# A change to a kernel

A Trainium2 kernel in raw Bass. Each change is traced through the code before it is run; then its result is given, and at the end why.

## The inputs

From the reference program:

~~~python
kernel_name = 'mk_xattn_seq_d2_seqx_r8_78e5ef'
~~~

The reference program's inputs, by name, type and shape:

~~~text
x: float32 [8, 256, 256]
ctx_2048: float32 [8, 1601, 256]
mask_Bx1xSxS2_ff0: float32 [8, 1, 256, 1601]
L0_xattn_Wq: float32 [256, 256]
L0_xattn_bq: float32 [256]
L0_xattn_Wk: float32 [256, 64]
L0_xattn_bk: float32 [64]
L0_xattn_Wv: float32 [256, 64]
L0_xattn_bv: float32 [64]
L0_xattn_Wo: float32 [256, 256]
L0_xattn_bo: float32 [256]
L0_xattn_gamma: float32 [256]
L0_xattn_beta: float32 [256]
L1_xattn_ln1_w: float32 [256]
L1_xattn_ln1_b: float32 [256]
L1_xattn_ln2_w: float32 [256]
L1_xattn_ln2_b: float32 [256]
L1_xattn_maa_x: float32 [256]
L1_xattn_maa_w1: float32 [256, 160]
L1_xattn_maa_w2: float32 [5, 32, 256]
L1_xattn_maa_stack: float32 [1, 5, 256]
L1_xattn_time_decay: float32 [256]
L1_xattn_td_w1: float32 [256, 64]
L1_xattn_td_w2: float32 [64, 256]
L1_xattn_u: float32 [32, 8, 1]
L1_xattn_Wr: float32 [256, 256]
L1_xattn_Wk: float32 [256, 256]
L1_xattn_Wv: float32 [256, 256]
L1_xattn_Wg: float32 [256, 256]
L1_xattn_Wo: float32 [256, 256]
L1_xattn_gn_w: float32 [256]
L1_xattn_gn_b: float32 [256]
L1_xattn_ffn_maa_k: float32 [256]
L1_xattn_ffn_maa_r: float32 [256]
L1_xattn_Wfk: float32 [256, 256]
L1_xattn_Wfr: float32 [256, 256]
L1_xattn_Wfv: float32 [256, 256]
~~~

## The kernel

This version passes the check below. Parts that the changes do not touch are left out, as marked.

~~~python
from contextlib import ExitStack
from math import prod
import concourse.bass as bass
from concourse import mybir
F32, BF16, I32 = mybir.dt.float32, mybir.dt.bfloat16, mybir.dt.int32
ACT, ALU, AX = mybir.ActivationFunctionType, mybir.AluOpType, mybir.AxisListType
P = 128
B, L, S, E = 8, 256, 1601, 256
NH, KV, HD = 32, 8, 8
G = NH // KV
EC, LC = E // P, L // P
NC = -(-S // P)
WIDTH = [min(P, S - P * c) for c in range(NC)]
NK = 4
PIECE = [(0, 401), (401, 400), (801, 400), (1201, 400)]
SCALE = float(HD) ** -0.5
# ... lines 17 to 22 stand in the diff
HEADROOM, LEAST = 45.0, 1e-30
GQ = 2
GROUPS = 2 * GQ
# ... lines 26 to 31 stand in the diff
T = TB * L
TC = T // P
NPAIR = B // TB
CHANNEL_VECTORS = ["bq", "ln1_w", "ln1_b", "ln2_w", "ln2_b", "maa_x", "s0", "s1", "s2", "s3", "s4",
                   "time_decay", "u", "gn_w", "gn_b", "ffn_maa_k", "ffn_maa_r"]
MIX_ORDER = [2, 1, 0, 3, 4]
# ... lines 38 to 44 stand in the diff
A_ROUNDS = [31, 32, 33, 34]
B_ROUNDS = [9, 10, 11, 12]
class Signal:
    def __init__(self, ctx, nc, name, per=1):
        self.sem, self.per = ctx.enter_context(nc.semaphore(name)), per
    def at(self, turn, k=None):
        return turn * self.per + (self.per if k is None else k)
# ... lines 52 to 66 left out
def build(nc, dram, out):
    ctx = ExitStack()
    with ctx:
        def sb(name, shape, dt=F32):
# ... lines 71 to 78 stand in the diff
        heads_up = sb("heads_up", [P, 32])
        heads_turned = sb("heads_turned", [P, 16])
        same = sb("same", [P, HD, 16])
        block = sb("block", [P, HD, 16])
        ones = sb("ones", [P, 1])
        w_kv = sb("w_kv", [P, EC, P])
        b_kv = sb("b_kv", [P, 1])
        w_q = sb("w_q", [P, EC, E])
        w_o = sb("w_o", [P, EC, E])
        chan = sb("chan", [P, len(CHANNEL_VECTORS), EC])
# ... lines 89 to 95 left out
        wsq = {n: sb("w_" + n, [P, EC, E]) for n in SQUARE_WEIGHTS}
# ... lines 97 to 100 left out
        ctx_t = sb("ctx_t", [P, EC, S])
        x_t = sb("x_t", [P, EC, L])
        kv32 = sb("kv32", [P, S])
        k_parts = sb("k_parts", [64, 3, S], BF16)
        k_rest = sb("k_rest", [64, S])
        q32 = sb("q32", [P, EC, L])
        q_parts = sb("q_parts", [P, 3, EC, L], BF16)
# ... lines 108 to 110 left out
        k_stack = [sb(f"k_stack{g}", [P, 2, S], BF16) for g in range(GQ)]
        q_stack = [sb(f"q_stack{g}", [P, 2, G, L], BF16) for g in range(GQ)]
# ... lines 113 to 128 left out
        partial_max = sb("partial_max", [P, 32, NK])
# ... lines 130 to 137 left out
        mix = sb("mix", [P, EC, L])
        h_a = sb("h_a", [P, L])
        h_b = sb("h_b", [32, L])
        tmp = [sb(f"tmp{n}", [P, EC, L]) for n in range(2)]
        xm = [sb(f"xm{n}", [P, EC, L]) for n in range(5)]
        td_h = sb("td_h", [64, L])
        k_c, r_c, g_c = (sb(n, [P, EC, L]) for n in ("k_c", "r_c", "g_c"))
        v_c = sb("v_c", [P, EC, L + 1])
        w_c = sb("w_c", [P, EC, L + 1])
        w_log = sb("w_log", [P, EC, L])
        vs = sb("vs", [P, HD, EC, L + 1])
# ... lines 149 to 157 left out
        raw_v, raw_g = xm[0], xm[1]
        psum = ctx.enter_context(nc.psum_tensor("psum", [P, 8, 512], F32))
        ps = [psum[:, 2 * s:2 * s + 2, :] for s in range(2)]
        po = psum[:, 4, :]
        def bank(n):
# ... lines 163 to 182 stand in the diff
        shift_turned = [sig(f"shift_turned{g}") for g in range(GQ)]
        shift_kept = [sig(f"shift_kept{g}") for g in range(GQ)]
        shift_split = [sig(f"shift_split{g}") for g in range(GQ)]
        shift_out = [sig(f"shift_out{g}", 16) for g in range(GQ)]
        shift_in = [sig(f"shift_in{g}", 32) for g in range(GQ)]
# ... lines 188 to 214 left out
        full_in = sig("full_in", 16 * GQ * NK)
        full_scored, full_reduced = sig("full_scored", GQ * UNITS), sig("full_reduced", GQ * UNITS)
        chunk_in = sig("chunk_in", 16 * STEPS)
# ... lines 218 to 243 stand in the diff
            for j in range(HD):
                p0 = 32 * (j % 4) + 16 * (j // 4)
                yield wsq["Wo"][p0:p0 + 16, :, :], wo_rows[j]
                yield gn[p0:p0 + 16, :, :], gn_rows[j][:, at_gn:at_gn + 2, :]
            yield first_rows[:, :, :, :], c["first_rows"]
            yield s_init[:, :, :, :], c["s_init"]
# ... lines 250 to 253 left out
        def _(sp):
            def load_ctx(a):
                src = dram["ctx_t"][a % B].rearrange("(c p) s -> p c s", p=P)
                for n, (at, w) in enumerate(PIECE):
                    sp.dma_start(ctx_t[:, :, at:at + w], src[:, :, at:at + w]).then_inc(ctx_in[n].sem, 16)
            def load_x_t(a):
                sp.dma_start(x_t[:, :, :], dram["x_t"][a % B].rearrange("(c p) l -> p c l", p=P)).then_inc(xt_in.sem, 16)
            def load_mask(a):
                sp.wait_ge(kv_proj.sem, kv_proj.at(a))
                sp.dma_start(ctx_t[:, :, :], dram["mask"][a % B].rearrange("(c p) s -> p c s", p=P))\
# ... lines 264 to 289 stand in the diff
                  .then_inc(shift_out[g].sem, 16)
            def shift_to_stack(n, g):
                sp.wait_ge(shift_out[g].sem, shift_out[g].at(n))
                src = shift_d[n % B, g].rearrange("t (u z k) l -> z t u (k l)", z=2, k=4)
                for half in range(2):
                    p0 = HALF * half + DOT
                    sp.dma_start(q_stack[g][p0:p0 + 3, :, :, :].rearrange("p t (u h) l -> p (t u) (h l)", u=2), src[half])\
                      .then_inc(shift_in[g].sem, 16)
            def load_x_rows(c):
                if c > 0:
                    sp.wait_ge(x0_ready.sem, x0_ready.at(c - 1))
                sp.dma_start(x_rows[:, :, :], dram["x"][c % B].rearrange("(c p) n -> p c n", p=P)).then_inc(x_in.sem, 16)
            def spread_v(c):
# ... lines 303 to 305 left out
                for j in range(HD):
                    p0 = 32 * (j % 4) + 16 * (j // 4)
                    src = v_c[p0:p0 + 16, :, :].rearrange("p e l -> p (e l)").rearrange("p (a n) -> p a n", a=1)
                    sp.dma_start(vs[:, j, :, :].rearrange("p e l -> p (e l)"), src.broadcast_to([16, HD, EC * (L + 1)]))\
# ... lines 310 to 315 left out
            def full_masks(n, g):
                for m, (at, w) in enumerate(PIECE):
                    before = g * UNITS + m * 32
                    sp.wait_ge(full_reduced.sem, full_reduced.at(n - B, before))
                    sp.dma_start(full_mask[:, :, 0:w],
                                 dram["mask"][n % B].rearrange("(c p) s -> p c s", p=P)[:, :, at:at + w])\
                      .then_inc(full_in.sem, 16)
            def chunk_masks(n, step):
                c = step % NC
                sp.wait_ge(scored.sem, scored.at(n, 2 * step))
                sp.dma_start(chunk_mask[:, :, 0:WIDTH[c]],
                             dram["mask"][n % B].rearrange("(c p) s -> p c s", p=P)[:, :, P * c:P * c + WIDTH[c]])\
                  .then_inc(chunk_in.sem, 16)
            def all_turns(lo, general):
                hi = lo + B
# ... lines 331 to 343 stand in the diff
                    sp.wait_ge(mask_seen.sem, mask_seen.at(lo))
                sp.wait_ge(kv_proj.sem, kv_proj.at(lo))
# ... lines 346 to 348 left out
                for it in range(lo, hi + 2):
                    f, a, b, c, d = elements(it, lo)
                    for step in range(STEPS):
                        if general and b is not None:
                            chunk_masks(b, step)
                        if step == 0:
                            if b is not None:
                                load_stacks(b, 1)
                            if c is not None:
                                load_x_rows(c)
                        if step == 8 and a is not None:
                            if it == lo and not general:
                                load_mask(a)
                            store_q_parts(a)
                            store_k_parts(a)
                        if step == 12 and d is not None and it <= hi:
# ... lines 365 to 379 left out
                        if step == 26 and a is not None:
                            load_stacks(a, 0)
# ... lines 382 to 385 left out
                            shift_to_stack(a, 0)
                        if step == 44 and f is not None and not general:
# ... lines 388 to 396 stand in the diff
            with sp.If(general > 0):
                store_out(B - 1)
# ... lines 399 to 406 left out
        def _(pool):
            n_link = [0]
            def link(ins):
                n_link[0] += 1
                ins.then_inc(pool_chained.sem, 1)
                pool.wait_ge(pool_chained.sem, n_link[0])
            def copy_v(n, g):
                src = v_st[:, :, 32 * g:32 * g + 32]
                nc.gpsimd.tensor_copy(v_aug[g][:, 0:NC - 1, :, 0:HD],
                                      src[:, 0:NC - 1, :].rearrange("p c (j d) -> p c j d", d=HD))\
                  .then_inc(v_copied[g].sem, 1)
                w = WIDTH[-1]
                nc.gpsimd.tensor_copy(v_aug[g][0:w, NC - 1, :, 0:HD],
                                      src[0:w, NC - 1, :].rearrange("p (j d) -> p j d", d=HD))\
                  .then_inc(v_copied[g].sem, 1)
            def split_k(a):
# ... lines 423 to 433 stand in the diff
                pool.wait_ge(q_out.sem, q_out.at(a - 1))
                nc.gpsimd.tensor_copy(q_parts[:, 0, :, :], q32[:, :, :]).then_inc(q_high.sem, 1)
                pool.wait_ge(q_high.sem, q_high.at(a))
                nc.gpsimd.tensor_tensor(q_rest[:, :, :], q32[:, :, :], q_parts[:, 0, :, :], ALU.subtract)\
                  .then_inc(q_r1.sem, 1)
                pool.wait_ge(q_r1.sem, q_r1.at(a))
                nc.gpsimd.tensor_copy(q_parts[:, 1, :, :], q_rest[:, :, :]).then_inc(q_mid.sem, 1)
                pool.wait_ge(q_mid.sem, q_mid.at(a))
                nc.gpsimd.tensor_tensor(q_parts[:, 2, :, :], q_rest[:, :, :], q_parts[:, 1, :, :], ALU.subtract)\
                  .then_inc(q_low.sem, 1)
            def root(c, n):
                pool.wait_ge(var_ready.sem, var_ready.at(c, n + 1))
                col = 0 if n == 0 else 1
                nc.gpsimd.tensor_tensor(rstd[:, :], moments[:, :, 1], eps[:, col:col + 1].broadcast_to([P, LC]), ALU.add)\
# ... lines 448 to 450 left out
            def add_bo(c):
                pool.wait_ge(x_in.sem, x_in.at(c))
                pool.wait_ge(late_in.sem, ALL_LATE)
                nc.gpsimd.tensor_tensor(x_rows[:, :, :], x_rows[:, :, :], rows[:, 0:1, :].broadcast_to([P, LC, E]), ALU.add)\
                  .then_inc(xb_ready.sem, 1)
            def mixed(c, n):
                pool.wait_ge(xxx_used.sem, xxx_used.at(c, n + 1))
                nc.gpsimd.tensor_tensor(xm[MIX_ORDER[n]][:, :, :], tmp[n % 2][:, :, :], xa[:, :, 1:L + 1], ALU.add)\
# ... lines 459 to 473 left out
            def prepare():
                pool.wait_ge(late_in.sem, ALL_LATE)
# ... lines 476 to 488 left out
                last.then_inc(prepared.sem, 1)
            def all_turns(lo):
                hi = lo + B
# ... lines 492 to 524 left out
            nc.gpsimd.memset(eps[:, 1:2], EPS1)
            nc.gpsimd.memset(minus_half[:, :], -0.5)
            nc.gpsimd.memset(ones[:, :], 1.0)
# ... lines 528 to 533 stand in the diff
            all_turns(0)
            pool.wait_ge(flagged.sem, 1)
            general = pool.value_load(flags[0:1, 0:1], min_val=0, max_val=1)
            with pool.If(general > 0):
                pool.wait_ge(out_stored.sem, out_stored.at(B - 1))
                all_turns(B)
# ... lines 540 to 558 stand in the diff
                    act.wait_ge(weighed.sem, turn_step - NP + 1)
                act.wait_ge(scored.sem, scored.at(b, 2 * step + t + 1))
                w = WIDTH[step % NC]
                nc.scalar.activation(probs[turn_step % NP][t][0:w, :, :], ps[t][0:w, :, :], ACT.Exp).then_inc(exped.sem, 1)
            def side(step, c, d):
                if d is not None:
                    if step == 2:
                        act.wait_ge(kk_done.sem, kk_done.at(d))
                        nc.scalar.activation(kk_relu[:, :, :], halves(7), ACT.Relu).then_inc(kk_relued.sem, 1)
                        act.wait_ge(kk_relued.sem, kk_relued.at(d))
                        nc.scalar.activation(kk_c[:, :, :], kk_relu[:, :, :], ACT.Square).then_inc(kk_ready.sem, 1)
                    if step == 0:
                        act.wait_ge(rr_done.sem, rr_done.at(d))
                        nc.scalar.activation(rr_tanh, halves(6), ACT.Tanh, scale=0.5).then_inc(rr_ready.sem, 1)
                if c is None:
                    return
                if step == 14:
                    act.wait_ge(h_done.sem, h_done.at(c))
                    nc.scalar.activation(h_a[:, :], bank(5)[:, 0:L], ACT.Tanh).then_inc(h_ready.sem, 1)
                    nc.scalar.activation(h_b[:, :], bank(5)[0:32, L:2 * L], ACT.Tanh).then_inc(h_ready.sem, 1)
                if step == 18:
                    act.wait_ge(td1_done.sem, td1_done.at(c))
                    nc.scalar.activation(td_h[:, :], bank(7)[0:64, 0:L], ACT.Tanh).then_inc(td1_ready.sem, 1)
                if step == 20:
                    act.wait_ge(td2_done.sem, td2_done.at(c))
                    for e in range(EC):
                        last = nc.scalar.activation(w_log[:, e, :], halves(6)[:, e, :], ACT.Exp, bias=vec("time_decay", e))
                    last.then_inc(w_log_ready.sem, 1)
                    act.wait_ge(w_log_ready.sem, w_log_ready.at(c))
                    act.wait_ge(cleared.sem, 1)
                    nc.scalar.activation(w_c[:, :, 1:L + 1], w_log[:, :, :], ACT.Exp, scale=-1.0).then_inc(w_ready.sem, 1)
                if step == 28:
                    act.wait_ge(g_done.sem, g_done.at(c))
                    nc.scalar.activation(g_tanh[:, :, :], halves(7), ACT.Tanh, scale=0.5).then_inc(gt_ready.sem, 1)
# ... lines 593 to 595 left out
                if step == 40:
                    act.wait_ge(o_var.sem, o_var.at(c))
                    nc.scalar.activation(std_o[:, :, :], halves(5), ACT.Sqrt, bias=eps[:, 1:2]).then_inc(std_ready.sem, 1)
            def all_turns(lo):
                project(lo)
                for it in range(lo, lo + B + 2):
                    f, a, b, c, d = elements(it, lo)
                    for step in range(STEPS):
                        if b is not None:
                            exp_tile(b, step, 0)
# ... lines 606 to 611 stand in the diff
            with act.If(general > 0):
                act.wait_ge(out_stored.sem, out_stored.at(B - 1))
                all_turns(B)
        @block_ctx.tensor
        def _(pe):
            def mm(dst, lhsT, rhs, start=True, stop=True):
                return nc.tensor.matmul(dst, lhsT, rhs, start=start, stop=stop)
            def project_kv(a, n, to):
                at, w = PIECE[n]
                pe.wait_ge(ctx_in[n].sem, ctx_in[n].at(a))
                for e in range(EC):
                    last = mm(bank(to)[:, 0:w], w_kv[:, e, :], ctx_t[:, e, at:at + w], e == 0, e == EC - 1)
                last.then_inc(kv_proj.sem, 1)
            def project_q(a, to):
                pe.wait_ge(xt_in.sem, xt_in.at(a))
                for m in range(EC):
                    for e in range(EC):
                        last = mm(halves(to)[:, m, :], w_q[:, e, P * m:P * m + P], x_t[:, e, :], e == 0, e == EC - 1)
                    last.then_inc(q_proj.sem, 1)
            def turn_v(a, part, to):
                pe.wait_ge(kv_biased.sem, kv_biased.at(a))
                chunks = range(8) if part == 0 else range(8, NC)
                for c in chunks:
                    w = WIDTH[c]
                    last = nc.tensor.transpose(bank(to)[0:w, 64 * (c % 8):64 * (c % 8) + 64], kv32[64:128, P * c:P * c + w],
                                               ident[64:128, 64:128])
                last.then_inc(v_turned.sem, 1)
            def sub_round(n, g, r):
                t, pair = r // 2, r % 2
                pe.wait_ge(stack_in[g].sem, stack_in[g].at(n))
                pe.wait_ge(sub_reduced[g].sem, sub_reduced[g].at(n, r))
                for u in range(4):
                    hd, lc = u // LC, u % LC
                    for half in range(2):
                        p0 = HALF * half
# ... lines 647 to 650 left out
            def full_rounds(n, g):
                base = g * UNITS
                pe.wait_ge(stack_in[g].sem, stack_in[g].at(n))
                for m, (at, w) in enumerate(PIECE):
                    pe.wait_ge(full_in.sem, full_in.at(n - B, 16 * (g * NK + m + 1)))
                    for u in range(32):
                        t, pair, half, hd, lc = u // 16, u // 8 % 2, u // 4 % 2, u // 2 % 2, u % 2
                        p0, dst = HALF * half, bank(6 + u % 2)[:, 0:w]
                        pe.wait_ge(full_reduced.sem, full_reduced.at(n - B, max(base + 32 * m + u - 1, 0)))
                        mm(dst, ident[:, :], full_mask[:, lc, 0:w], True, False)
                        mm(dst, q_stack[g][p0:p0 + DOT, t, 2 * pair + hd, P * lc:P * lc + P],
                           k_stack[g][p0:p0 + DOT, t, at:at + w], False, True).then_inc(full_scored.sem, 1)
            def turn_shift(n, g):
                pe.wait_ge(shift_neg[g].sem, shift_neg[g].at(n))
                mm(bank(6)[0:32, 0:P], neg_shift[:, :], ident[:, :]).then_inc(shift_turned[g].sem, 1)
            def score_tile(b, step, t, general):
# ... lines 667 to 669 left out
                if c == 0 and t == 0 and pair == 0:
                    pe.wait_ge(stack_in[g].sem, stack_in[g].at(b))
                    pe.wait_ge(shift_in[g].sem, shift_in[g].at(b))
                pe.wait_ge(exped.sem, max(tile - 1, 0))
                for half in range(2):
                    p0 = HALF * half
# ... lines 676 to 721 left out
            def gather(c, part):
                for j in range(4 * part, 4 * part + 4):
                    pe.wait_ge(y_ready.sem, y_ready.at(c, j + 1))
                    p0 = 32 * (j % 4)
# ... lines 726 to 771 left out
            def side(step, it, lo, general):
                f, a, b, c, d = elements(it, lo)
                if c is not None:
# ... lines 775 to 777 left out
                    elif step == 2:
                        pe.wait_ge(o_normed.sem, o_normed.at(c, 4))
                        if c == lo and not general:
                            pe.wait_ge(late_in.sem, ALL_LATE)
                            pe.wait_ge(prepared.sem, 1)
# ... lines 783 to 828 left out
                    elif step == 34:
                        if f is not None:
                            pe.wait_ge(kv_biased.sem, kv_biased.at(f, 2))
# ... lines 832 to 837 left out
                    elif step == 38:
                        pe.wait_ge(d_squared.sem, d_squared.at(c))
                        mm(bank(5), block[:, :, :], d_sq[:, :, :]).then_inc(o_var.sem, 1)
                    elif step == 44:
                        pe.wait_ge(og_ready.sem, og_ready.at(c))
                        if f is not None:
                            pe.wait_ge(kv_biased.sem, kv_biased.at(f, 3))
# ... lines 845 to 868 left out
                if b is not None:
# ... lines 870 to 883 left out
                    elif step == 42:
                        if c is not None:
                            pe.wait_ge(std_ready.sem, std_ready.at(c))
                        elif f is not None:
                            pe.wait_ge(kv_biased.sem, kv_biased.at(f, 2))
                        turn_output(b, 2, 5)
                if a is not None:
                    if it == lo and step in (2, 4):
                        for n in (step - 2, step - 1):
# ... lines 893 to 896 left out
                            else:
                                pe.wait_ge(kv_biased.sem, kv_biased.at(a, n - 1))
# ... lines 899 to 903 left out
                if c is not None:
# ... lines 905 to 911 left out
                    elif step == 28:
                        pe.wait_ge(rk_ready.sem, rk_ready.at(c))
                        mm(bank(6), same[:, :, :], rk[:, :, :]).then_inc(rk_summed.sem, 1)
                    elif step == 36:
# ... lines 916 to 920 left out
                        mm(bank(7), block[:, :, :], o_c[:, :, :]).then_inc(o_mean.sem, 1)
                if f is not None:
                    for n in range(NK):
# ... lines 924 to 927 left out
                        elif n == 1:
                            pe.wait_ge(kv_biased.sem, kv_biased.at(f, 1))
# ... lines 930 to 936 left out
                    if step == 46:
                        pe.wait_ge(kv_biased.sem, kv_biased.at(f))
# ... lines 939 to 948 stand in the diff
                pe.wait_ge(q_scaled.sem, q_scaled.at(a))
                pe.wait_ge(v_kept.sem, v_kept.at(a))
# ... lines 951 to 956 left out
            def all_turns(lo, general):
                first_projection(lo, general)
                for it in range(lo, lo + B + 2):
                    f, a, b, c, d = elements(it, lo)
                    for step in range(0, STEPS, 2):
# ... lines 962 to 984 left out
                            weigh(b, step - 1)
                        if it == B and step == 8 and not general:
# ... lines 987 to 996 stand in the diff
            with pe.If(general > 0):
                pe.wait_ge(out_stored.sem, out_stored.at(B - 1))
                all_turns(B, True)
        @block_ctx.vector
        def _(dve):
            n_link = [0]
            def link(ins):
                n_link[0] += 1
                ins.then_inc(chained.sem, 1)
                dve.wait_ge(chained.sem, n_link[0])
            def scale_q(a, at):
                dve.wait_ge(q_proj.sem, q_proj.at(a))
                if a > 0:
                    dve.wait_ge(q_low.sem, q_low.at(a - 1))
                for m in range(EC):
                    last = nc.vector.tensor_scalar(q32[:, m, :], halves(at)[:, m, :], vec("bq", m), SCALE, ALU.add, ALU.mult)
                last.then_inc(q_scaled.sem, 1)
            def bias_kv(f, n, at_bank):
                at, w = PIECE[n]
                dve.wait_ge(kv_proj.sem, kv_proj.at(f, n + 1))
                if n == 0:
                    dve.wait_ge(v_turned.sem, v_turned.at(f - 1))
                    dve.wait_ge(k_low.sem, k_low.at(f - 1))
                nc.vector.tensor_scalar(kv32[:, at:at + w], bank(at_bank)[:, 0:w], b_kv[:, 0:1], None, ALU.add)\
                  .then_inc(kv_biased.sem, 1)
# ... lines 1022 to 1032 left out
            def see_mask(a, lc):
                dve.wait_ge(mask_in.sem, mask_in.at(a))
                nc.vector.tensor_reduce(mask_max[:, a, lc:lc + 1], ctx_t[:, lc, :], AX.X, ALU.max,
                                        apply_absolute_value=True).then_inc(mask_seen.sem, 1)
# ... lines 1037 to 1041 left out
            def reduce_full(n, g):
# ... lines 1043 to 1049 left out
                nc.vector.tensor_reduce(row_max[:, :], partial_max[:, :, :], AX.X, ALU.max).then_inc(sub_reduced[g].sem, 4)
# ... lines 1051 to 1077 left out
            def keep_output(b, group):
                dve.wait_ge(weighed.sem, weighed.at(b, NC * (group + 1)))
                dve.wait_ge(o_turned.sem, o_turned.at(b, group))
                nc.vector.tensor_copy(o_raw[:, :], po).then_inc(o_kept.sem, 1)
# ... lines 1082 to 1136 left out
            def state_pass(c, j):
# ... lines 1138 to 1144 left out
                flat = vs[:, j, :, :].rearrange("p e l -> p (e l)")
                nc.vector.tensor_tensor_scan(flat, w_c[:, :, :].rearrange("p e l -> p (e l)"), flat, 0.0, ALU.mult, ALU.add)\
                  .then_inc(s_ready.sem, 1)
            def count_over():
                low = xn[:, :, :].rearrange("p c n -> p (c n)")
                link(nc.vector.tensor_scalar(low, r_den[:, :, :, :].rearrange("p b g n -> p (b g n)"), LEAST, None, ALU.is_lt))
                nc.vector.tensor_reduce(over[:, 0:1], low, AX.X, ALU.max)
                link(nc.vector.tensor_reduce(over[:, 1:2], mask_max[:, :, :], AX.XY, ALU.max))
# ... lines 1153 to 1161 left out
            def write_out(d):
                dve.wait_ge(rr_ready.sem, rr_ready.at(d))
                dve.wait_ge(ff_done.sem, ff_done.at(d))
                nc.vector.scalar_tensor_tensor(ff, rr_tanh, 1.0, halves(6), ALU.add, ALU.mult).then_inc(ff_used.sem, 1)
                dve.wait_ge(ff_used.sem, ff_used.at(d))
                if d > 0:
                    dve.wait_ge(out_stored.sem, out_stored.at(d - 1))
# ... lines 1169 to 1193 stand in the diff
                        for n in range(NK):
                            bias_kv(a, n, KV_SECOND[n])
# ... lines 1196 to 1198 left out
                        if not general:
                            see_mask(a, 0)
                            see_mask(a, 1)
                    if c is not None:
# ... lines 1203 to 1205 left out
                        nc.vector.tensor_copy(attn_t[:, :, :], halves(5)).then_inc(attn_kept.sem, 1)
                    if it > lo and a is not None:
                        keep_v(a, 0, 6)
                        if not general:
                            see_mask(a, 0)
                    if c is not None:
                        dve.wait_ge(xb_ready.sem, xb_ready.at(c))
                        dve.wait_ge(wo_done.sem, wo_done.at(c))
                        nc.vector.tensor_tensor(x0[:, :, :], halves(5), x_rows[:, :, :], ALU.add).then_inc(x0_ready.sem, 1)
                        dve.wait_ge(x0_ready.sem, x0_ready.at(c))
                        row_moments(x0, c, 0)
                        link(scaled_rows(x0, x0, c, 0))
                        link(nc.vector.tensor_tensor(x0[:, :, :], x0[:, :, :], rows[:, 1:2, :].broadcast_to([P, LC, E]), ALU.mult))
# ... lines 1219 to 1248 left out
                    if c is not None:
# ... lines 1250 to 1255 left out
                        nc.vector.tensor_copy(v_c[:, :, 1:L + 1], halves(6)).then_inc(v_ready.sem, 1)
# ... lines 1257 to 1259 left out
                        nc.vector.tensor_copy(k_c[:, :, :], halves(5)).then_inc(k_ready.sem, 1)
# ... lines 1261 to 1266 left out
                    if c is not None:
# ... lines 1268 to 1270 left out
                        nc.vector.tensor_copy(r_c[:, :, :], halves(6)).then_inc(r_ready.sem, 1)
# ... lines 1272 to 1307 left out
                    if c is not None:
                        dve.wait_ge(gathered.sem, gathered.at(c))
                        dve.wait_ge(bonus_ready.sem, bonus_ready.at(c))
                        nc.vector.tensor_tensor(o_c[:, :, :], halves(5), bonus[:, :, :], ALU.add).then_inc(o_ready.sem, 1)
                    if a is not None:
                        split_shift(a, 0)
                    if c is not None:
                        dve.wait_ge(o_ready.sem, o_ready.at(c))
                        dve.wait_ge(o_mean.sem, o_mean.at(c))
                        nc.vector.tensor_tensor(d_c[:, :, :], o_c[:, :, :], halves(7), ALU.subtract).then_inc(d_ready.sem, 1)
# ... lines 1318 to 1322 left out
                    if c is not None:
                        dve.wait_ge(d_ready.sem, d_ready.at(c))
                        dve.wait_ge(std_ready.sem, std_ready.at(c))
                        link(nc.vector.reciprocal(std_o[:, :, :], std_o[:, :, :]))
                        link(nc.vector.tensor_tensor(o_c[:, :, :], d_c[:, :, :], std_o[:, :, :], ALU.mult))
# ... lines 1328 to 1330 left out
                        link(last)
# ... lines 1332 to 1335 left out
                    if c is not None:
                        dve.wait_ge(x1_done.sem, x1_done.at(c))
                        nc.vector.tensor_tensor(x1[:, :, :], halves(6), x0[:, :, :], ALU.add).then_inc(x1_ready.sem, 1)
# ... lines 1339 to 1342 left out
                    if c is not None:
                        scaled_rows(xn, x1, c, 2).then_inc(xn2_ready.sem, 1)
                        dve.wait_ge(xt2_turned.sem, xt2_turned.at(c))
# ... lines 1346 to 1359 stand in the diff
            general = dve.value_load(flags[0:1, 0:1], min_val=0, max_val=1)
            with dve.If(general > 0):
                dve.wait_ge(out_stored.sem, out_stored.at(B - 1))
                all_turns(B, True)
def kernel(**inputs):
# ... lines 1365 to 1402 left out
    dram = {n: nc.dram_tensor("in_" + n, v.shape, _mybir.dt.from_np(v.dtype), kind="ExternalInput").ap()
# ... lines 1404 to 1408 left out
~~~

## The check

Each version is built for the chip and then run in the instruction-level simulator with its race detector on. The run must end, and the outputs must be finite and agree with the reference within bounds. A version can fail by a data race, a semaphore race, a deadlock, NaN or inf, wrong values, a read of memory that it has not written, or a refusal by the build. The simulator fills memory that was never written with NaN and refuses most reads of bytes that still belong to an earlier tile. The race detector takes semaphore waits and drains, with what follows from them, as order. Queue order serves between TensorE's matmuls and transposes, except in the row-tile case below; on another engine it does not order a compute instruction's write after an earlier compute instruction's read, whatever the distance. It also counts as data races, when nothing orders them, two engines on one PSUM bank and 32-partition quadrant, reads included; two matmuls from different row tiles of one tiling mode into one bank and quadrant; and two Pool instructions in which different Q7 cores both read or both write the same 16 partitions, the cores being counted from each operand's start partition. A wait on an engine's compute instruction covers its earlier compute instructions. Most reads of SBUF or PSUM bytes last written under another tensor's name are refused, padding included.

## Change 1, to the kernel above

~~~diff
--- before.py
+++ after.py
@@ -17,6 +17,7 @@
 EPS0, EPS1 = 1e-6, 1e-5
 Q_PARTS = (0, 1, 2, 0, 1, 0)
 K_PARTS = (0, 0, 0, 1, 1, 2)
+RUNS = [(0, 3), (3, 2), (5, 1)]
 NR = len(Q_PARTS)
 DOT = NR * HD
 HALF = 64
@@ -26,6 +27,7 @@
 STEPS = GROUPS * NC
 TILES = 2 * STEPS
 HALF_STEPS = STEPS // GQ
+SPLIT = [(0, 801), (801, 800)]
 NP = 3
 UNITS = 32 * NK
 TB = 2
@@ -38,7 +40,7 @@
 SQUARE_WEIGHTS = ["Wr", "Wk", "Wv", "Wg", "Wo", "Wfk", "Wfr", "Wfv"]
 DIVIDED = (NC + 1, 3 * NC + 1)
 LIGHT = (2, 8, 10, 18, 38, 42, 48)
-KV_FIRST = (7, 5, 7, 5)
+KV_FIRST = (0, 1, 2, 3)
 KV_SECOND = (5, 6, 5, 6)
 KV_BANK = (5, 5, 6, 7)
 KV_STEP = [30, 32, 40, 40]
@@ -71,8 +73,8 @@
             return ctx.enter_context(nc.sbuf_tensor(name, shape, dt))
         def sig(name, per=1):
             return Signal(ctx, nc, name, per)
-        k_st_d = nc.dram_tensor("k_stacked", [B, KV, NR, HD, S], BF16).ap()
-        q_st_d = nc.dram_tensor("q_stacked", [B, NH, NR, HD, L], BF16).ap()
+        k_st_d = nc.dram_tensor("k_stacked", [B, NR, KV, HD, S], BF16).ap()
+        q_st_d = nc.dram_tensor("q_stacked", [B, NH, 3, HD, L], BF16).ap()
         shift_d = nc.dram_tensor("shift_stacked", [B, GQ, 3, 32, P], BF16).ap()
         ident = sb("ident", [P, P])
         heads = sb("heads", [P, 32])
@@ -163,20 +165,22 @@
             return psum[:, n, :]
         def halves(n):
             return psum[:, n, :].rearrange("p (c l) -> p c l", c=2)
-        early_in, late_in = sig("early_in", 16 * 5), sig("late_in")
-        cleared, prepared, acc_cleared, v_ones = sig("cleared"), sig("prepared"), sig("acc_cleared"), sig("v_ones")
+        early_in, early_q, late_in = sig("early_in", 16 * 2), sig("early_q", 16 * 3), sig("late_in")
+        cleared, cleared_up = sig("cleared"), sig("cleared_up")
+        prepared, acc_cleared, v_ones, warmed = sig("prepared"), sig("acc_cleared"), sig("v_ones"), sig("warmed")
         chained, pool_chained = sig("chained"), sig("pool_chained")
         ctx_in = [sig(f"ctx_in{n}", 16) for n in range(NK)]
         xt_in, x_in, mask_in = sig("xt_in", 16), sig("x_in", 16), sig("mask_in", 16)
         kv_proj, kv_biased = sig("kv_proj", NK), sig("kv_biased", NK)
         q_proj, q_scaled = sig("q_proj", EC), sig("q_scaled")
         k_high, k_r1, k_mid, k_low = sig("k_high"), sig("k_r1"), sig("k_mid"), sig("k_low")
+        first_high, first_r1, first_mid = sig("first_high", 2), sig("first_r1", 2), sig("first_mid", 2)
         q_high, q_r1, q_mid, q_low = sig("q_high"), sig("q_r1"), sig("q_mid"), sig("q_low")
-        k_out, q_out = sig("k_out", 16 * NR), sig("q_out", 16 * NR * EC)
+        k_out, q_out = sig("k_out", 16 * len(RUNS)), sig("q_out", 16 * 3 * EC)
         v_turned, v_kept = sig("v_turned", 2), sig("v_kept", 2)
         v_copied = [sig(f"v_copied{g}", 2) for g in range(GQ)]
         mask_seen = sig("mask_seen", LC)
-        stack_in = [sig(f"stack_in{g}", 64) for g in range(GQ)]
+        stack_in = [sig(f"stack_in{g}", 16 * 2 * (2 + len(RUNS))) for g in range(GQ)]
         sub_scored = [sig(f"sub_scored{g}", 4) for g in range(GQ)]
         sub_reduced = [sig(f"sub_reduced{g}", 4) for g in range(GQ)]
         shift_neg = [sig(f"shift_neg{g}") for g in range(GQ)]
@@ -218,26 +222,42 @@
         def vec(name, c):
             n = CHANNEL_VECTORS.index(name)
             return chan[:, n, c:c + 1]
+        def split_turn(a):
+            return a - 1 - a // B
+        def load_stack_half(eng, n, g, half):
+            k0, p0 = 4 * g + 2 * half, HALF * half
+            for t in range(2):
+                eng.dma_start(k_stack[g][p0:p0 + DOT, t, :], k_st_d[n % B, :, k0 + t])\
+                  .then_inc(stack_in[g].sem, 16)
+            for r0, m in RUNS:
+                lo, hi = p0 + HD * r0, p0 + HD * (r0 + m)
+                eng.dma_start(q_stack[g][lo:hi, :, :, :].rearrange("p t h l -> p (t h) l"),
+                              q_st_d[n % B][4 * k0:4 * k0 + 8, 0:m].rearrange("h r d l -> (r d) h l"))\
+                  .then_inc(stack_in[g].sem, 16)
+        def store_queries(eng, a):
+            for m in range(3):
+                for c in range(EC):
+                    eng.dma_start(q_st_d[a % B][16 * c:16 * c + 16, m], q_parts[:, m, c, :]).then_inc(q_out.sem, 16)
         def elements(it, lo):
             return [n if lo <= n < lo + B else None for n in (it + 2, it + 1, it, it - 1, it - 2)]
         def late_loads():
             c = dram
-            yield heads[:, :], c["heads"]
-            for m in range(HD):
-                yield heads_turned[16 * m:16 * m + 16, :], c["ident"][0:16, 0:16]
             yield w_o[:, :, :], c["L0_xattn_Wo"].rearrange("(c p) n -> p c n", p=P)
             for n, name in enumerate(["L0_xattn_bo", "L0_xattn_gamma", "L0_xattn_beta"]):
                 yield rows[:, n, :], c[name].rearrange("(a n) -> a n", a=1).broadcast_to([P, E])
             yield w1[:, :, :], c["L1_xattn_maa_w1"].rearrange("(c p) n -> p c n", p=P)
+            for n in ["Wr", "Wk", "Wfk", "Wfr", "Wfv"]:
+                yield wsq[n][:, :, :], c[n + "_t"].rearrange("(c p) n -> p c n", p=P)
+            yield raw_v[:, :, :], c["Wv_t"].rearrange("(c p) n -> p c n", p=P)
+            yield raw_g[:, :, :], c["Wg_t"].rearrange("(c p) n -> p c n", p=P)
+            yield heads[:, :], c["heads"]
+            for m in range(HD):
+                yield heads_turned[16 * m:16 * m + 16, :], c["ident"][0:16, 0:16]
             for f in range(4):
                 yield w2[32 * f:32 * f + 32, :], c["L1_xattn_maa_w2"][f]
             yield w2_last[:, :], c["L1_xattn_maa_w2"][4]
             yield td1[:, :, :], c["L1_xattn_td_w1"].rearrange("(c p) n -> p c n", p=P)
             yield td2[:, :], c["L1_xattn_td_w2"]
-            for n in ["Wr", "Wk", "Wfk", "Wfr", "Wfv"]:
-                yield wsq[n][:, :, :], c[n + "_t"].rearrange("(c p) n -> p c n", p=P)
-            yield raw_v[:, :, :], c["Wv_t"].rearrange("(c p) n -> p c n", p=P)
-            yield raw_g[:, :, :], c["Wg_t"].rearrange("(c p) n -> p c n", p=P)
             wo_rows = c["Wo_t"].rearrange("(c h j) n -> j h c n", c=EC, j=HD)
             gn_rows = c["chan"].rearrange("(h j) n c -> j h n c", j=HD)
             at_gn = CHANNEL_VECTORS.index("gn_w")
@@ -264,26 +284,21 @@
                   .then_inc(mask_in.sem, 16)
             def store_k_parts(a):
                 sp.wait_ge(k_low.sem, k_low.at(a))
-                for r, n in enumerate(K_PARTS):
-                    sp.dma_start(k_st_d[a % B][:, r], k_parts[:, n, :]).then_inc(k_out.sem, 16)
+                for r0, m in RUNS:
+                    src = k_parts[:, K_PARTS[r0], :].rearrange("p (a s) -> p a s", a=1)
+                    sp.dma_start(k_st_d[a % B, r0:r0 + m].rearrange("r k d s -> (k d) r s"), src.broadcast_to([64, m, S]))\
+                      .then_inc(k_out.sem, 16)
             def store_q_parts(a):
                 sp.wait_ge(q_low.sem, q_low.at(a))
-                for r, n in enumerate(Q_PARTS):
-                    for c in range(EC):
-                        sp.dma_start(q_st_d[a % B][16 * c:16 * c + 16, r], q_parts[:, n, c, :]).then_inc(q_out.sem, 16)
-            def load_stacks(n, g):
+                store_queries(sp, a)
+            def load_stacks(n, g, halves=(0, 1)):
                 if n > 0:
                     sp.wait_ge(scored.sem, scored.at(n - 1, TILES // GQ * (g + 1)))
                     sp.wait_ge(sub_reduced[g].sem, sub_reduced[g].at(n - 1))
                 sp.wait_ge(k_out.sem, k_out.at(n))
                 sp.wait_ge(q_out.sem, q_out.at(n))
-                for half in range(2):
-                    k0, p0 = 4 * g + 2 * half, HALF * half
-                    sp.dma_start(k_stack[g][p0:p0 + DOT, :, :],
-                                 k_st_d[n % B][k0:k0 + 2].rearrange("k r d s -> (r d) k s")).then_inc(stack_in[g].sem, 16)
-                    sp.dma_start(q_stack[g][p0:p0 + DOT, :, :, :].rearrange("p t h l -> p (t h) l"),
-                                 q_st_d[n % B][4 * k0:4 * k0 + 8].rearrange("h r d l -> (r d) h l"))\
-                      .then_inc(stack_in[g].sem, 16)
+                for half in halves:
+                    load_stack_half(sp, n, g, half)
             def shift_to_dram(n, g):
                 sp.wait_ge(shift_split[g].sem, shift_split[g].at(n))
                 sp.dma_start(shift_d[n % B, g].rearrange("t m l -> m t l"), shift_parts[:, :, :])\
@@ -331,13 +346,18 @@
                 load_ctx(lo)
                 load_x_t(lo)
                 if not general:
-                    load_mask(lo)
+                    sp.dma_start(w_q[:, :, :], dram["L0_xattn_Wq"].rearrange("(c p) n -> p c n", p=P))\
+                      .then_inc(early_q.sem, 16)
+                    sp.dma_start(chan[:, :, :], dram["chan"]).then_inc(early_q.sem, 16)
+                    sp.dma_start(ident[:, :], dram["ident"]).then_inc(early_q.sem, 16)
                     sp.wait_ge(cleared.sem, 1)
+                    sp.wait_ge(cleared_up.sem, 1)
                 store_k_parts(lo)
-                store_q_parts(lo)
-                load_stacks(lo, 0)
+                load_stacks(lo, 0, (0,))
                 if general:
                     full_masks(lo, 0)
+                else:
+                    load_mask(lo)
                 shift_to_dram(lo, 0)
                 shift_to_stack(lo, 0)
                 if not general:
@@ -388,9 +408,6 @@
                             load_mask(f)
             sp.dma_start(w_kv[:, :, :], dram["w_kv"].rearrange("(c p) n -> p c n", p=P)).then_inc(early_in.sem, 16)
             sp.dma_start(b_kv[:, :], dram["b_kv"]).then_inc(early_in.sem, 16)
-            sp.dma_start(w_q[:, :, :], dram["L0_xattn_Wq"].rearrange("(c p) n -> p c n", p=P)).then_inc(early_in.sem, 16)
-            sp.dma_start(chan[:, :, :], dram["chan"]).then_inc(early_in.sem, 16)
-            sp.dma_start(ident[:, :], dram["ident"]).then_inc(early_in.sem, 16)
             all_turns(0, False)
             sp.wait_ge(flagged.sem, 1)
             general = sp.value_load(flags[0:1, 0:1], min_val=0, max_val=1)
@@ -423,11 +440,11 @@
                 pool.wait_ge(kv_biased.sem, kv_biased.at(a))
                 pool.wait_ge(k_out.sem, k_out.at(a - 1))
                 nc.gpsimd.tensor_copy(k_parts[:, 0, :], kv32[0:64, :]).then_inc(k_high.sem, 1)
-                pool.wait_ge(k_high.sem, k_high.at(a))
+                pool.wait_ge(k_high.sem, k_high.at(split_turn(a)))
                 nc.gpsimd.tensor_tensor(k_rest[:, :], kv32[0:64, :], k_parts[:, 0, :], ALU.subtract).then_inc(k_r1.sem, 1)
-                pool.wait_ge(k_r1.sem, k_r1.at(a))
+                pool.wait_ge(k_r1.sem, k_r1.at(split_turn(a)))
                 nc.gpsimd.tensor_copy(k_parts[:, 1, :], k_rest[:, :]).then_inc(k_mid.sem, 1)
-                pool.wait_ge(k_mid.sem, k_mid.at(a))
+                pool.wait_ge(k_mid.sem, k_mid.at(split_turn(a)))
                 nc.gpsimd.tensor_tensor(k_parts[:, 2, :], k_rest[:, :], k_parts[:, 1, :], ALU.subtract).then_inc(k_low.sem, 1)
             def split_q(a):
                 pool.wait_ge(q_scaled.sem, q_scaled.at(a))
@@ -528,6 +545,12 @@
             for g in range(GQ):
                 last = nc.gpsimd.memset(v_aug[g][:, :, :, HD:HD + 1], 1.0)
             last.then_inc(v_ones.sem, 1)
+            pool.wait_ge(v_ones.sem, 1)
+            link(nc.gpsimd.memset(k_stack[1][32:64, :, :], 1.0))
+            link(nc.gpsimd.memset(q_stack[1][32:64, :, :, :], 0.0))
+            link(nc.gpsimd.memset(k_stack[1][96:128, :, :], 1.0))
+            nc.gpsimd.memset(q_stack[1][96:128, :, :, :], 0.0).then_inc(cleared_up.sem, 1)
+            pool.wait_ge(cleared_up.sem, 1)
             pool.wait_ge(ctx_in[NK - 1].sem, ctx_in[NK - 1].at(0))
             for dst, src in late:
                 pool.dma_start(dst, src).then_inc(late_in.sem, 16)
@@ -540,19 +563,39 @@
         @block_ctx.scalar
         def _(act):
             def project(a):
+                turn = a // B
                 act.wait_ge(early_in.sem, early_in.at(0))
-                for n, (at, w) in enumerate(PIECE):
+                def biased(n):
+                    at, w = PIECE[n]
                     act.wait_ge(kv_proj.sem, kv_proj.at(a, n + 1))
                     nc.scalar.activation(kv32[:, at:at + w], bank(KV_FIRST[n])[:, 0:w], ACT.Identity, bias=b_kv[:, 0:1])\
                       .then_inc(kv_biased.sem, 1)
-                act.wait_ge(kv_biased.sem, kv_biased.at(a))
-                nc.scalar.activation(k_parts[:, 0, :], kv32[0:64, :], ACT.Copy).then_inc(k_high.sem, 1)
+                def high(h):
+                    at, w = SPLIT[h]
+                    act.wait_ge(kv_biased.sem, kv_biased.at(a, 2 * h + 2))
+                    nc.scalar.activation(k_parts[:, 0, at:at + w], kv32[0:64, at:at + w], ACT.Copy).then_inc(first_high.sem, 1)
+                def mid(h):
+                    at, w = SPLIT[h]
+                    act.wait_ge(first_r1.sem, first_r1.at(turn, h + 1))
+                    nc.scalar.activation(k_parts[:, 1, at:at + w], k_rest[:, at:at + w], ACT.Copy).then_inc(first_mid.sem, 1)
+                biased(0)
+                biased(1)
+                high(0)
+                biased(2)
+                mid(0)
+                biased(3)
+                high(1)
+                mid(1)
                 act.wait_ge(q_scaled.sem, q_scaled.at(a))
                 nc.scalar.activation(q_parts[:, 0, :, :], q32[:, :, :], ACT.Copy).then_inc(q_high.sem, 1)
-                act.wait_ge(k_r1.sem, k_r1.at(a))
-                nc.scalar.activation(k_parts[:, 1, :], k_rest[:, :], ACT.Copy).then_inc(k_mid.sem, 1)
                 act.wait_ge(q_r1.sem, q_r1.at(a))
                 nc.scalar.activation(q_parts[:, 1, :, :], q_rest[:, :, :], ACT.Copy).then_inc(q_mid.sem, 1)
+                act.wait_ge(q_low.sem, q_low.at(a))
+                store_queries(act, a)
+                act.wait_ge(cleared.sem, 1)
+                act.wait_ge(k_out.sem, k_out.at(a))
+                act.wait_ge(q_out.sem, q_out.at(a))
+                load_stack_half(act, a, 0, 1)
             def exp_tile(b, step, t):
                 turn_step = b * STEPS + step
                 if t == 0 and turn_step >= NP:
@@ -606,6 +649,7 @@
                             exp_tile(b, step, 1)
                         side(step, c, d)
             act.wait_ge(v_ones.sem, 1)
+            nc.scalar.activation(partial_max[:, 0, 0:1], ones[:, :], ACT.Exp).then_inc(warmed.sem, 1)
             all_turns(0)
             act.wait_ge(flagged.sem, 1)
             general = act.value_load(flags[0:1, 0:1], min_val=0, max_val=1)
@@ -939,10 +983,13 @@
                         project_q(f, 7)
             def first_projection(a, general):
                 for n in range(NK):
-                    if n >= 2:
-                        pe.wait_ge(kv_biased.sem, kv_biased.at(a, n - 1))
                     project_kv(a, n, KV_FIRST[n])
+                pe.wait_ge(early_q.sem, early_q.at(0))
                 project_q(a, 6)
+                if a == 0:
+                    pe.wait_ge(cleared.sem, 1)
+                    zeros = vs[:, 0:2, :, :].rearrange("p j e l -> p (j e l)")
+                    mm(po, zeros[:, 0:P], zeros[:, P:P + 512]).then_inc(acc_cleared.sem, 1)
                 pe.wait_ge(kv_biased.sem, kv_biased.at(a))
                 turn_v(a, 0, 5)
                 turn_v(a, 1, 7)
@@ -987,10 +1034,7 @@
                             pe.wait_ge(over_counted.sem, 1)
                             mm(psum[0:1, 4, 0:1], over[:, 2:3], ones[:, :]).then_inc(over_summed.sem, 1)
             pe.wait_ge(early_in.sem, early_in.at(0))
-            pe.wait_ge(cleared.sem, 1)
             pe.wait_ge(v_ones.sem, 1)
-            zeros = vs[:, 0:2, :, :].rearrange("p j e l -> p (j e l)")
-            mm(po, zeros[:, 0:P], zeros[:, P:P + 512]).then_inc(acc_cleared.sem, 1)
             all_turns(0, False)
             pe.wait_ge(flagged.sem, 1)
             general = pe.value_load(flags[0:1, 0:1], min_val=0, max_val=1)
@@ -1169,25 +1213,35 @@
                 nc.vector.scalar_tensor_tensor(y_out[:, :, :], ff, 0.5, x1[:, :, :], ALU.mult, ALU.add)\
                   .then_inc(out_ready.sem, 1)
             def all_turns(lo, general):
+                def rest(h):
+                    at, w = SPLIT[h]
+                    dve.wait_ge(first_high.sem, first_high.at(lo // B, h + 1))
+                    nc.vector.tensor_tensor(k_rest[:, at:at + w], kv32[0:64, at:at + w], k_parts[:, 0, at:at + w],
+                                            ALU.subtract).then_inc(first_r1.sem, 1)
+                def low(h):
+                    at, w = SPLIT[h]
+                    dve.wait_ge(first_mid.sem, first_mid.at(lo // B, h + 1))
+                    return nc.vector.tensor_tensor(k_parts[:, 2, at:at + w], k_rest[:, at:at + w], k_parts[:, 1, at:at + w],
+                                                   ALU.subtract)
+                rest(0)
+                low(0)
+                rest(1)
                 scale_q(lo, 6)
-                dve.wait_ge(k_high.sem, k_high.at(lo))
-                nc.vector.tensor_tensor(k_rest[:, :], kv32[0:64, :], k_parts[:, 0, :], ALU.subtract).then_inc(k_r1.sem, 1)
+                low(1).then_inc(k_low.sem, 1)
                 dve.wait_ge(q_high.sem, q_high.at(lo))
                 nc.vector.tensor_tensor(q_rest[:, :, :], q32[:, :, :], q_parts[:, 0, :, :], ALU.subtract).then_inc(q_r1.sem, 1)
-                dve.wait_ge(k_mid.sem, k_mid.at(lo))
-                nc.vector.tensor_tensor(k_parts[:, 2, :], k_rest[:, :], k_parts[:, 1, :], ALU.subtract).then_inc(k_low.sem, 1)
                 dve.wait_ge(q_mid.sem, q_mid.at(lo))
                 nc.vector.tensor_tensor(q_parts[:, 2, :, :], q_rest[:, :, :], q_parts[:, 1, :, :], ALU.subtract)\
                   .then_inc(q_low.sem, 1)
                 keep_v(lo, 0, 5)
                 keep_v(lo, 1, 7)
-                if not general:
-                    see_mask(lo, 0)
-                    see_mask(lo, 1)
                 for r in range(4):
                     reduce_step(lo, 0, r, general)
                 negate_shift(lo, 0)
                 split_shift(lo, 0)
+                if not general:
+                    see_mask(lo, 0)
+                    see_mask(lo, 1)
                 for it in range(lo, lo + B + 2):
                     f, a, b, c, d = elements(it, lo)
                     if it == lo and a is not None:
@@ -1346,14 +1400,13 @@
                         token_differences(c, 0, 7, "ln2_w", "ln2_b")
                         shift_mix(xr2, "ffn_maa_r", xr2_ready)
                         shift_mix(xk2, "ffn_maa_k", xk2_ready)
-            for g in range(GQ):
-                for p0 in (32, 96):
-                    nc.vector.memset(k_stack[g][p0:p0 + 32, :, :], 1.0)
-                    nc.vector.memset(q_stack[g][p0:p0 + 32, :, :, :], 0.0)
+            for p0 in (32, 96):
+                nc.vector.memset(k_stack[0][p0:p0 + 32, :, :], 1.0)
+                nc.vector.memset(q_stack[0][p0:p0 + 32, :, :, :], 0.0)
             nc.vector.memset(w_c[:, :, 0:1], 0.0)
             nc.vector.memset(v_c[:, :, 0:1], 0.0)
             nc.vector.memset(vs[:, 0:2, :, :], 0.0).then_inc(cleared.sem, 1)
-            dve.wait_ge(early_in.sem, early_in.at(0))
+            dve.wait_ge(early_q.sem, early_q.at(0))
             all_turns(0, False)
             dve.wait_ge(flagged.sem, 1)
             nc.vector.memset(idle[:, :], 0.0)
~~~

### Trace

1. The hunks in order.
- `RUNS`, `SPLIT`: new constants.
- `KV_FIRST` becomes PSUM banks 0 to 3.
- `k_st_d` becomes `[B, NR, KV, HD, S]`; `q_st_d` keeps 3 parts.
- New signals `early_q`, `cleared_up`, `warmed`, `first_high`, `first_r1`, `first_mid`; `k_out` 48, `q_out` 96, `stack_in` 160 a turn.
- New helpers `split_turn`, `load_stack_half`, `store_queries`; `late_loads` reordered.
- SP: broadcast key store, `w_q`, `chan`, `ident` after the context, half 0 of the first stack only, `load_mask(lo)` later.
- Pool: `split_k` counts by `split_turn`; four memsets of `k_stack[1]`, `q_stack[1]`.
- ACT: `project` in two halves, query store, stack half 1, a warm-up Exp into `partial_max`.
- PE: wait on `kv_biased` dropped, wait on `early_q`, zero matmul into `po` moved.
- DVE: `rest`, `low`, `see_mask` later, memsets of group 0 only, wait on `early_q`.

2. Layouts. `RUNS` give stack rows 0-2, 3-4, 5. The query load takes parts `0:m`: 0,1,2 / 0,1 / 0, which is `Q_PARTS`. The key store repeats `K_PARTS[0]=0` three times, `K_PARTS[3]=1` twice, `K_PARTS[5]=2` once, which is `K_PARTS`. `k_st_d[n % B, :, k0 + t]` is 6×8×S against 48 partitions, in (r d) order. Does `"(r d)"` group after `0:m`? The r step is `HD*L` and the d step is `L`, so it does. `"(k d)"` is adjacent in the new key layout. The source's zero step sits in dim 1; the Trainium skill, "DMA: Bandwidth & Descriptors", allows a source to repeat. The destination names each element once.

3. DMA counts. `k_out`: 3×16 = 48. `q_out`: 3×2×16 = 96. `stack_in`: a half is 2+3 DMAs = 80, both halves 160 = `16*2*(2+3)`. For turn 0, group 0, SP gives 80 and ACT gives 80; `sub_round` waits on 160, the full sum. Can turn 1's increments fill in? `load_stacks(1, 0)` first waits `scored.at(0, 52)`, after PE's wait. On `q_out`, SP's store for element 1 follows `load_stacks(lo, 0, (0,))`, which waited for 96.

4. `split_turn`. Pool now alone raises `k_high`, `k_r1`, `k_mid`, for elements other than `lo`. a=1 gives 0, wait 1; a=4 gives 3, wait 4; a=7 gives 6, wait 7; a=9 gives 7, wait 8. The counts run on without a gap. The calls of `split_k` are left out. `k_low` still rises once for `lo`, from `low(1)`.

5. PSUM banks 0 to 3 are also `ps`. Could a score matmul meet ACT's `biased` reads? `first_projection` waits `kv_biased.at(a)` = 4 before `turn_v`, and all scoring follows on PE. The four pieces have four banks, so the dropped wait guarded only reuse. In the second pass PE waits `out_stored.at(B - 1)` first. Banks 5, 6, 7 serve `turn_v` and `project_q` as before.

6. The key split. `SPLIT[0]` is columns 0-800, pieces 0 and 1; `high(0)` waits `kv_biased` 2, `high(1)` waits 4. `rest(h)` waits `first_high` h+1, `mid(h)` waits `first_r1`, `low(h)` waits `first_mid`, which follows `first_r1`, so `k_rest` is complete. A cycle? ACT: high0, mid0, high1, mid1, then `q_scaled`; DVE: rest0, low0, rest1, `scale_q`, low1. `scale_q` needs only `q_proj`, which needs `early_q` and `xt_in`, both issued before SP's first wait. `k_low` on `low(1)` covers `low(0)`. No cycle forms.

7. Early loads. `chan` is read by `scale_q` after DVE's `early_q` wait; `w_q` and `ident` after PE's. ACT reads `chan` later, behind waits on DVE. `b_kv` reaches DVE's `bias_kv` through `first_high`, which follows ACT's `early_in` wait.

8. Memsets against stack loads. They cover partitions 32-63 and 96-127; the loads cover 0-47 and 64-111, so they overlap. SP waits `cleared` and `cleared_up`; ACT waits `cleared` before half 1 of group 0. PE's reads of group 1 follow `stack_in[1]`, issued by SP after `cleared_up`. On Pool, the memset from partition 32 and the one from 96 are different tensors' or partitions' bytes and each is linked; the first follows `pool.wait_ge(v_ones.sem, 1)` and the last is waited on.

9. `load_mask(lo)` still waits `kv_proj.at(a)` before overwriting `ctx_t`. Does the later `see_mask` deadlock? It waits only `mask_in`, issued before `shift_to_dram`. SP waits `mask_seen.at(lo)` before the next context load. The order holds.

10. The zero matmul writes bank 4 after `cleared`, reading `vs[:, 0:2]`. `spread_v` rewrites `vs` only after `v_ready`, which follows later PE instructions, and a wait on those covers this one. `acc_cleared` still rises once, at a=0.

11. The warm-up: `nc.scalar.activation(partial_max[:, 0, 0:1], ones[:, :], ACT.Exp).then_inc(warmed.sem, 1)`. `ones` is written on Pool before the `v_aug` memsets that raise `v_ones`, which ACT waits on. No printed line waits on `warmed`. Is the write ordered before DVE's use of `partial_max`? DVE's `rest(0)` waits `first_high`, raised by a later ACT instruction, which covers the warm-up, and the reductions come after `rest(0)`. DVE's writes to `partial_max` are left out. The Exp takes no bias argument, like the Exp in `exp_tile`; both operands are SBUF fp32 `[128, 1]`.

12. Writes after reads on one engine. ACT's `high` and `mid` write `k_parts` first at a=0. At a=8 the last of the earlier readers are the stores of element 7, which PE followed through `stack_in`, and ACT waits `out_stored`. Pool's `split_k(1)` waits `k_out.at(0)`, which follows `k_low` and thus all reads of `k_rest`. `split_q(1)` waits `q_out.at(0)` = 96, now raised by ACT's stores. `bias_kv` for element 1 waits `k_low.at(0)` before rewriting `kv32`.

13. ACT's DMAs. `store_queries(act, a)` follows `act.wait_ge(q_low.sem, ...)`, which follows `q_mid` and `q_high`. Its stack load waits both `k_out` and `q_out` in full. All are bf16 to bf16 copies with no cast. The shift DMAs write partitions 48-50 and 112-114, apart from the loads, and SP has waited on the memsets.

14. `late_loads` holds the same entries, waited on as `ALL_LATE`; only the order moves.

15. Weighing. No printed line shows an unordered access, a short count or a cycle. The riskiest new access is ACT's load into `k_stack[0][64:112]` and `q_stack[0][64:112]`, closed by `act.wait_ge(cleared.sem, 1)` and the waits on `k_out` and `q_out`. Next come the unwaited `warmed` write, covered through `first_high`, and a possible refusal of the broadcast store or the 3-D key source. The version is expected to pass.

Verdict before the run: it passes the check (chance of passing: 72 in 100).

### Result

The version passed the check. It also gave the right result on a Trainium2 chip.

## Why change 1 passed

A near version failed with a data race:

~~~text
RaceCondition: Serialization hazard (Pool instruction with Q7 core 0 writing SBUF partitions 96-111 then Pool instruction with Q7 core 6 writing SBUF partitions 96-111): the earlier instruction is Pool instruction #15 and engine Pool is only synchronized with Pool instructions through #14 when the current instruction issues; two Q7 cores both reading, or both writing, the same 16 SBUF partitions at the same time can corrupt data and hang the Pool engine (seen on trn2 hardware). Make the Pool engine wait for the earlier instruction's completion before it issues the current one.
Earlier instruction:
[cut]
~~~

From that version to this one:

~~~diff
--- before.py
+++ after.py
@@ -551,4 +551,5 @@
             link(nc.gpsimd.memset(k_stack[1][96:128, :, :], 1.0))
             nc.gpsimd.memset(q_stack[1][96:128, :, :, :], 0.0).then_inc(cleared_up.sem, 1)
+            pool.wait_ge(cleared_up.sem, 1)
             pool.wait_ge(ctx_in[NK - 1].sem, ctx_in[NK - 1].at(0))
             for dst, src in late:
~~~

The tight place is the block of four Pool memsets that the change adds. The check's rule and the message decide it: two Pool instructions in which different Q7 cores, counted from each operand's start partition, write the same 16 partitions need a wait or an explicit drain between them.

`nc.gpsimd.memset(q_stack[1][96:128, :, :, :], 0.0)` starts at partition 96, so its core 0 writes 96-111, as the message's earlier instruction does. Core 6 on 96-111 (6×16 = 96) fits an operand starting at partition 0. The message is cut before naming the pair. The later instruction is likely the first such Pool instruction after the `late` loads; part of Pool's `all_turns` is left out.

In the near version this memset raised `cleared_up` and only SP waited on it; the three earlier memsets were linked. `pool.wait_ge(cleared_up.sem, 1)` closes the gap. Before the change these memsets ran on DVE, outside this rule.

The Trainium skill, "GPSIMD Engine Reference", says consecutive Pool instructions are no barrier between cores. The near version on a chip: not run.

The trace in hindsight. Step 8 decided it, noting the first memset follows `v_ones`, each is linked and "the last is waited on". It did not state the core rule, and its remark "different tensors' or partitions' bytes" compares the memsets only with each other, while the fault lay between the last one and a later Pool instruction; different tensors' bytes give no protection there, since the rule goes by partitions. Step 15 ranked ACT's stack load riskiest, not the Pool memsets.

Steps 4 and 11 rested on left-out lines: the `split_k` calls and DVE's writes to `partial_max`. The result settles step 15's doubts: the build took the broadcast key store and the 3-D key source, and the unwaited `warmed` write raised no race.

To carry over. When work moves to Pool with an operand that starts above partition 0, check for a Pool wait or an explicit drain between each such instruction, the last of the block included, and any earlier or later Pool instruction in which a different Q7 core writes the same 16 partitions where it writes, or reads them where it reads. A semaphore that only another engine waits on does not by itself hold back the next Pool instruction.
